# A change to a kernel

A Trainium2 kernel in raw Bass. Each change is traced through the code before it is run; then its result is given, and at the end why.

## The inputs

From the reference program:

~~~python
kernel_name = 'mk_cond_resid_d4_seqx_r4_9c0c0f'
~~~

The reference program's inputs, by name, type and shape:

~~~text
x: float32 [32, 64, 512]
itok_B_1_198: int32 [32]
itok_B_0_3: int32 [32]
itok_B_0_6: int32 [32]
itok_Bx257_0_4111: int32 [32, 257]
itok_B_37_3939: int32 [32]
L0_cond_weights: float32 [200, 64, 64]
L1_cond_W_base: float32 [512, 512]
L1_cond_Wt: float32 [512, 512]
L1_cond_A: float32 [4, 16, 512]
L1_cond_B_w: float32 [4, 512, 16]
L1_cond_Wp: float32 [512, 512]
L1_cond_scaling: float32 [4]
L2_cond_W: float32 [512, 512]
L2_cond_A: float32 [8, 16, 512]
L2_cond_Bm: float32 [8, 512, 16]
L2_cond_scalings: float32 [8]
L3_cond_Wq: float32 [512, 512]
L3_cond_Wk: float32 [256, 512]
L3_cond_Wv: float32 [256, 512]
L3_cond_Wo: float32 [512, 512]
L3_cond_q_norm_scale: float32 [64]
L3_cond_k_norm_scale: float32 [64]
L3_cond_k_blocks: float32 [4112, 4, 16, 64]
L3_cond_v_blocks: float32 [4112, 4, 16, 64]
~~~

## The kernel

This version passes the check below. Parts that the changes do not touch are left out, as marked.

~~~python
from contextlib import ExitStack
import numpy as np
import concourse.bass as bass
from concourse import mybir
F32 = mybir.dt.float32
F32R = mybir.dt.float32r
ARENA = 26880
I32 = mybir.dt.int32
U32 = mybir.dt.uint32
ALU = mybir.AluOpType
ACT = mybir.ActivationFunctionType
AX = mybir.AxisListType
NB, T, D, HD = 32, 64, 512, 64
# ... lines 14 to 21 left out
NCYCLE = NB + 3
# ... lines 23 to 37 left out
NCF = _columns(CF, [("ident", 128), ("band", 320), ("iotac", 256), ("la", 160), ("lb", 160), ("iota16", 16),
# ... lines 39 to 43 left out
def _banks():
    front = [(("d12", 0), 4), (("u12",), 3), (("d12", 1), 5), (("d12", 2), 6), (("d12", 3), 7)]
    front += [(("x1", 0, fc), fc) for fc in range(4)] + [(("u1",), 4), (("vt",), 5), (("v12",), 6), (("vu",), 7)]
    for G in range(NG):
        front += [(("z1", G), 4), (("z2", G), 5)]
        if G == 2:
            front += [(("win",), 6)]
# ... lines 51 to 55 left out
        for p in range(4 * G, 4 * G + 4):
            front += [(("kv", p), 4 + p % 4)]
# ... lines 58 to 63 left out
    turned = [("qt", 0), ("kt", 0, 0), ("kt", 0, 1)]
    outs = [("o", b) for b in range(NB)]
    wide = [("f", p) for p in range(NPAIR)]
    for b in range(NB):
        turned += [("pt", 4 * b), ("pt", 4 * b + 1)]
        if b + 1 < NB:
            turned += [("kt", b + 1, 0), ("kt", b + 1, 1)]
        if b % 2 == 1 and b + 1 < NB:
            turned += [("qt", b // 2 + 1)]
# ... lines 73 to 75 left out
        table[key] = (bank, times[bank])
        times[bank] += 1
    for banks, uses in (((0, 1), score), ((4, 5, 6, 7), turned), ((2,), outs), ((3,), wide)):
        for i, key in enumerate(uses):
            bank = banks[i % len(banks)]
            table[key] = (bank, times[bank])
            times[bank] += 1
    return table
SEMS = (
# ... lines 85 to 91 stand in the diff
    "ci", "cf", "id", "fs", "x", "stage0", "stage1", "stage2", "stage3", "blk", "wt", "at", "wp", "bt", "u2r", "v2r",
    "wb0", "wb1", "wb2", "wb3", "w20", "w21", "w22", "w23", "wqr", "wkr", "wor", "n0", "n1", "nq0", "nq1", "ql0", "ql1", "out0", "out1", "new0", "new1", "new2", "new3",
) + tuple(f"{k}{s}{h}{c}" for k in ("old", "patch") for s in range(RO) for h in range(2) for c in range(2))
def program(nc, X, W0, WB, WT, AT, BT, WP, W2, A2, V2D, WQKV, WO, KV, TBL, CFD, CID, FSD, SCR, SCRQ, out):
    ctx = ExitStack()
    with ctx:
        S = {name: ctx.enter_context(nc.semaphore("s_" + name)) for name in SEMS}
        def sb(name, shape, dt=F32):
            return ctx.enter_context(nc.sbuf_tensor(name, shape, dt))
        psum = [ctx.enter_context(nc.psum_tensor(f"ps{i}", [128, 512], F32)) for i in range(8)]
        PS = _banks()
        def at_(*key):
            return psum[PS[key][0]]
        def bank(*key):
            return S[f"b{PS[key][0]}"]
        def out_of(*key):
            return S[f"b{PS[key][0]}"], PS[key][1] + 1
# ... lines 109 to 120 left out
        ident = c("ident")
# ... lines 122 to 130 left out
        w0i = sb("w0i", [128, 16], I32)
        sq = sb("sq", [128, 2, 512])
        yy = sb("yy", [128, 512])
        t1 = sb("t1", [128, 512])
# ... lines 135 to 137 left out
        nt = sb("nt", [128, 2, 512])
# ... lines 139 to 157 left out
        wkv = halves("wkv", 12288, [128, 4, 512])
# ... lines 159 to 168 left out
        wo = halves("wo", 1024, [128, 4, 512])
# ... lines 170 to 176 left out
        qraw = [place("qrawa", 7680, [128, 512]), place("qrawb", 15872, [128, 512])]
# ... lines 178 to 190 left out
        d1r = slot(1)
        d2r = slot(2)
        last = slot(3).rearrange("p a n -> p (a n)")
        w0 = last[:, 0:1024].rearrange("p (a b n) -> p a b n", a=2, b=4)
# ... lines 195 to 209 left out
        win = tmq[0:32, 1344:1664]
        wine = tmq[0:32, 1664:1984]
        small = sb("small", [128, 160])
        ti = sb("ti", [128, 24], I32)
# ... lines 214 to 223 left out
        tB = small[0:32, 89:105]
        vB = small[0:32, 105:121]
        gB = small[0:32, 121:137]
        VA = sb("VA", [128, 16], F32R)
        ones = sb("ones", [32, 128])
        VB = sb("VB", [32, 16], F32R)
        block = ctx.enter_context(nc.Block())
        PAIRS = range(NPAIR)
        KJ = [("k", p, 8 * (p // 4) + p % 4) for p in PAIRS]
# ... lines 233 to 239 stand in the diff
            return (p, u) if 0 <= p < NPAIR else (None, 0)
        ALL = slice(None)
        def part(t, *ix):
            return tuple(a[ix] for a in t)
        def twice(key):
            return at_(key)[:, 0:256].rearrange("p (a n) -> p a n", n=64).unsqueeze(2).to_broadcast([128, 4, 2, 64])
        @block.tensor
        def _(pe):
            mm, tr = nc.tensor.matmul, nc.tensor.transpose
            def empty(*key):
# ... lines 250 to 252 left out
                return psum[b]
            def three(ps, w, x, start, stop):
                mm(ps, w[1], x[0], start=start, stop=False)
                mm(ps, w[0], x[1], start=False, stop=False)
                return mm(ps, w[0], x[0], start=False, stop=stop)
            def layer0(G):
                pe.wait_ge(S["x"], 16 * (G + 1))
                pe.wait_ge(S["w0"], G + 1)
                for fc in range(4):
                    ps = empty("x1", G, fc)
                    for p in range(4):
                        ins = mm(ps[:, p * 128:(p + 1) * 128], xs[:, p, fc * 128:(fc + 1) * 128], w0[:, G % 2, p, :],
                                 start=True, stop=True)
                    ins.then_inc(S["x1"])
            def factors():
# ... lines 268 to 270 left out
                for i in range(4):
                    for j in range(4):
                        ins = mm(ps[:, i * 64:(i + 1) * 64], wp[:, j, i * 128:(i + 1) * 128], bt[:, j, :],
# ... lines 274 to 278 left out
                for i in range(4):
                    for j in range(4):
                        ins = mm(ps[:, i * 64:(i + 1) * 64], wt[:, j, i * 128:(i + 1) * 128], at[:, j, :],
                                 start=(j == 0), stop=(j == 3))
                ins.then_inc(S["u1"])
            def products():
                for j in range(4):
                    pe.wait_ge(S["d12i"], j + 1)
                    for i in range(4):
                        ps = empty("d12", i) if j == 0 else at_("d12", i)
                        ins = mm(ps[:, :], d1r[:, j, i * 128:i * 128 + 128], d2r[:, j, :], start=(j == 0), stop=(j == 3))
# ... lines 290 to 293 left out
                for i in range(4):
                    C = slice(i * 128, i * 128 + 128)
                    for j in range(4):
                        ins = mm(ps[:, C], d1r[:, j, C], u2r[:, j, :], start=(j == 0), stop=(j == 3))
                ins.then_inc(S["u12"])
            def products_low():
                pe.wait_ge(*out_of("vt"))
                ps = empty("v12")
                for j in range(4):
                    ins = mm(ps[:, :], v1T[:, j, :], d2r[:, j, :], start=(j == 0), stop=(j == 3))
                ins.then_inc(S["v12"])
                ps = empty("vu")
                for j in range(4):
                    ins = mm(ps[:, 0:128], v1T[:, j, :], u2r[:, j, :], start=(j == 0), stop=(j == 3))
                ins.then_inc(S["vu"])
            def ranks(G):
                ps = empty("z1", G)
                if G == 0:
                    pe.wait_ge(*out_of("u1"))
                for k in range(4):
                    pe.wait_ge(*out_of("x1", G, k))
                    ins = three(ps[:, :], part(u1, ALL, k, ALL), part(x1, ALL, k, ALL), k == 0, k == 3)
                ins.then_inc(S["z1"])
                ps = empty("z2", G)
                if G == 0:
                    pe.wait_ge(*out_of("u12"))
                for k in range(4):
                    three(ps[:, :], part(u12, ALL, k, ALL), part(x1, ALL, k, ALL), k == 0, False)
            def ranks_low(G):
                ps = at_("z2", G)
                if G == 0:
                    pe.wait_ge(S["vuc"], 1)
# ... lines 326 to 338 stand in the diff
                if G == 0 and o == 0:
                    pe.wait_ge(S["v12c"], 1)
                mm(ps[:, :], v12[1][:, C], zs[:, :], start=False, stop=False)
                mm(ps[:, :], v12[0][:, C], zs[:, :], start=False, stop=False)
            def second(G, o):
                C = slice(o * 128, o * 128 + 128)
                if o == 0:
                    if G == 0:
                        pe.wait_ge(S["v2c"], 1)
                    pe.wait_ge(S["z2c"], G + 1)
                three(at_("x3", G, o)[:, :], part(v2, ALL, C), part(z2, ALL, ALL), False, True).then_inc(S["x3"])
            def kv(p):
                G = p // 4
                C = slice((p % 4) * 128, (p % 4) * 128 + 128)
                ps = empty("kv", p)
                for k in range(4):
                    if p % 4 == 0:
                        pe.wait_ge(S["x3l"], 4 * G + k + 1)
                    ins = three(ps[:, :], part(x3, ALL, k, C), part(wkv, ALL, k, ALL), k == 0, k == 3)
                ins.then_inc(S["kv"])
# ... lines 359 to 364 left out
            def qt(p):
                pe.wait_ge(S[f"ql{p % 2}"], 16 * (p // 2 + 1))
                ps = empty("qt", p)
                for gp in range(2):
                    for h in range(2):
                        o = ps[:, gp * 256:(gp + 1) * 256].rearrange("p (b h t) -> p h b t", b=2, h=2)[:, h]
                        ins = tr(o, ql[:, p % 2, h * 256 + gp * 128:h * 256 + gp * 128 + 128], ident)
                ins.then_inc(S["qt"])
            def index_old():
                pe.wait_ge(S["rows"], 1)
                ps = empty("io")
                for j in range(2):
                    ins = tr(ps[:, j * 32:(j + 1) * 32], rows[:, j * 128:(j + 1) * 128], c("ident", 0, 32)[:, 0:32])
                ins.then_inc(S["io"])
            def index_spread():
                pe.wait_ge(S["E"], 1)
                ps0 = empty("spA")
                mm(ps0[:, 0:320], ones[:, :], E[:, 0:10, :], start=True, stop=True)
                ps1 = empty("spB")
                mm(ps1[:, 0:352], ones[:, :], E[:, 10:21, :], start=True, stop=True)
                ps = empty("bw")
                mm(ps[:, 0:1], E[:, 16:20, :], ones[:, 0:1], start=True, stop=True)
                mm(ps[0:32, 8:9], E[:, 20, :], ones[:, 0:1], start=True, stop=True).then_inc(S["bw"])
            def index_kill():
                pe.wait_ge(S["cross"], 1)
                ps = empty("kill")
                mm(ps[:, 0:16], CA[:, 0:128], vA, start=True, stop=False)
                mm(ps[:, 0:16], CB[:, 0:128], vB, start=False, stop=True)
                mm(ps[0:32, 16:32], CA[:, 128:160], vA, start=True, stop=False)
                mm(ps[0:32, 16:32], CB[:, 128:160], vB, start=False, stop=True).then_inc(S["kill"])
            def index_win():
                pe.wait_ge(S["alive"], 1)
                ps = empty("win")
# ... lines 398 to 404 stand in the diff
                ps = empty("winT")
# ... lines 406 to 431 stand in the diff
                if G == 0:
                    pe.wait_ge(S["wkv"], 1)
                if G == 1:
                    index_old()
                    index_spread()
                for p in range(4 * G, 4 * G + 4):
                    kv(p)
                    if p == 5:
                        index_kill()
                if G < NG - 1:
                    layer0(G + 1)
                if G == 0:
                    pe.wait_ge(S["wqc"], 1)
                for p in range(4 * G, 4 * G + 4):
                    q(p)
            def keys(b):
# ... lines 448 to 452 left out
                for gp in range(2):
                    ps = empty("kt", b, gp)
                    for c_ in range(2):
                        ins = tr(ps[:, c_ * 128:(c_ + 1) * 128], KVo[:, p % RO, h * 2 + c_, gp * 128:(gp + 1) * 128], ident)
                    if h == 0:
                        ins = tr(ps[:, 256:384], KVn[:, p % 4, gp * 128:(gp + 1) * 128], ident)
                    ins.then_inc(S["kt"])
            def scores(j):
                b, gp = j // 2, j % 2
                p, h = b // 2, b % 2
                if j % 4 == 0:
                    pe.wait_ge(*out_of("qt", p))
                pe.wait_ge(*out_of("kt", b, gp))
                ps = (empty("s", 2 * j), empty("s", 2 * j + 1))
                C = slice(gp * 256 + h * 128, gp * 256 + h * 128 + 128)
                for g2, R in enumerate((slice(0, 64), slice(64, 128))):
                    mm(ps[g2][:, 0:320], qT[R, p % RQ, C], ks[R, p % 2, gp, h * 320:h * 320 + 320], start=True,
                       stop=True).then_inc(S["s"])
            def turn(j):
                a = 64 - 64 * (j // 2 % 2)
                for n in (2 * j, 2 * j + 1):
                    pe.wait_ge(S["exp"], n + 1)
                    ps = empty("pt", n)
                    for c_ in range(3):
                        ins = tr(ps[:, c_ * 128:(c_ + 1) * 128], Pp[:, n % RP, a + c_ * 128:a + c_ * 128 + 128], ident)
                    ins.then_inc(S["pt"])
            def values(j):
                b, gp = j // 2, j % 2
                p, h = b // 2, b % 2
                ps = empty("o", b) if gp == 0 else at_("o", b)
                for n in (2 * j, 2 * j + 1):
                    pe.wait_ge(*out_of("pt", n))
                old_v = [KVo[:, p % RO, h * 2 + c_, 256:512] for c_ in range(2)]
                new_v = [KVn[:, p % 4, 256:512]]
                for c_, val in enumerate(new_v + old_v if h else old_v + new_v):
                    for g2 in range(2):
                        g = 2 * gp + g2
                        ins = mm(ps[g2 * 64:g2 * 64 + 64, gp * 128:gp * 128 + 128], val[:, g * 64:g * 64 + 64],
# ... lines 491 to 493 left out
            def sums(b):
                pe.wait_ge(S["rs"], b + 1)
                ps = at_("o", b)
                for gp in range(2):
                    ins = tr(ps[:, 256 + gp * 128:384 + gp * 128], rs[:, b % 2, gp * 128:gp * 128 + 128], ident)
                ins.then_inc(S["rt"])
            def final(p, k):
                ps = at_("f", p)
                if k == 0:
                    if p == 0:
                        pe.wait_ge(S["wo"], 2)
                    empty("f", p)
                    for j in range(4):
                        mm(ps[:, j * 128:(j + 1) * 128], x3T[:, j, p * 128:(p + 1) * 128], ident, is_transpose=True,
# ... lines 508 to 510 left out
                x = part(wo, ALL, k, ALL)
                for i, j in ((1, 0), (0, 1), (0, 0)):
                    ins = mm(ps[:, :], w[i], x[j], start=False, stop=(k == 3 and i == j), skip_group_check=True)
                if k == 3:
                    ins.then_inc(S["f"])
            qt(0)
            keys(0)
            for b in range(NCYCLE):
                now, past = b < NB, 1 <= b <= NB
                if now:
                    scores(2 * b)
                if past:
                    values(2 * b - 2)
                    values(2 * b - 1)
                if now:
                    scores(2 * b + 1)
                if past:
                    sums(b - 1)
                if now:
# ... lines 530 to 541 stand in the diff
        def _(act):
            copy = nc.scalar.copy
            def x1c(G):
                for fc in range(4):
                    act.wait_ge(S["x1"], 4 * G + fc + 1)
# ... lines 547 to 561 stand in the diff
            def root(kind, p, i):
                act.wait_ge(S["ssum"], i + 1)
                r = ss[:, i % 2, 0:4 if kind == "k" else 8]
                nc.scalar.activation(r, r, ACT.Sqrt, bias=c("eps")).then_inc(S["root"])
            def new_v(p):
                act.wait_ge(S["ky"], p + 1)
                if p >= 2:
                    act.wait_ge(S[f"n{p % 2}"], 16 * (p // 2))
                copy(nt[:, p % 2, 256:512], at_("kv", p)[:, 256:512]).then_inc(bank("kv", p))
            for i in range(4):
                act.wait_ge(S["d12"], i + 1)
                copy(d12[0][:, i, :], at_("d12", i)[:, :]).then_inc(S["d12h"])
            act.wait_ge(S["u12"], 1)
            copy(u12[0][:, :, :].rearrange("p a b -> p (a b)"), at_("u12")[:, :]).then_inc(S["u12h"])
# ... lines 576 to 579 left out
            for k in range(4):
                copy(wkv[0][:, k, :], wkr[:, k, :]).then_inc(S["wkvh"])
# ... lines 582 to 585 left out
            nc.scalar.activation(sc[:, 0, :], sq[:, 0, :], ACT.Sin)
            nc.scalar.activation(sc[:, 1, :], yy[:, :], ACT.Sin).then_inc(S["sincos"])
            act.wait_ge(S["sincos"], 1)
            def split_wo(i):
                act.wait_ge(S["wor"], 16 * (i + 1))
                copy(wo[0][:, 2 * i, :], wor[:, 0, :])
                copy(wo[0][:, 2 * i + 1, :], wor[:, 1, :]).then_inc(S["woh"])
            for G in range(NG):
                for o in range(4):
                    act.wait_ge(S["x3"], 4 * G + o + 1)
                    copy(x3[0][:, o, :], at_("x3", G, o)[:, :])
                    copy(x3T[:, o, G * 512:(G + 1) * 512], at_("x3", G, o)[:, :]).then_inc(bank("x3", G, o))
                square(*KJ[4 * G])
                for p in range(4 * G, 4 * G + 4):
                    root(*KJ[p])
                    if p % 4 < 3:
                        square(*KJ[p + 1])
                    new_v(p)
                if G < NG - 1:
                    x1c(G + 1)
                else:
# ... lines 607 to 618 stand in the diff
                    act.wait_ge(S["s"], 8 * (p - RQ) + 8)
                copy(qT[:, p % RQ, :], at_("qt", p)[:, :]).then_inc(bank("qt", p))
            def kth(b, gp):
                p, h = b // 2, b % 2
                act.wait_ge(S["kt"], 2 * b + gp + 1)
                if p >= 2:
                    act.wait_ge(S["s"], 8 * (p - 2) + 6 + 2 * gp)
                first, last = ((0, 384), (384, 640))[h]
                copy(ks[:, p % 2, gp, first:last], at_("kt", b, gp)[:, 0:last - first]).then_inc(bank("kt", b, gp))
            def turned_p(m):
# ... lines 629 to 632 left out
                copy(PT[:, m % RT, :], at_("pt", m)[:, 0:384]).then_inc(bank("pt", m))
            def exponent(n):
                act.wait_ge(*out_of("s", n))
# ... lines 636 to 641 left out
            def sums_o(b):
                act.wait_ge(S["rt"], b + 1)
                copy(rT[:, b % 2, :], at_("o", b)[:, 256:512]).then_inc(S["rtc"])
            def high_o(b):
                act.wait_ge(*out_of("o", b))
                if b >= 4:
                    act.wait_ge(S["f"], b // 2 - 1)
                copy(oTd[0][:, b // 2 % 2, :, :, b % 2 * 64:b % 2 * 64 + 64],
                     On[:, b % 2, :].rearrange("p (g h t) -> p g h t", g=2, h=2)).then_inc(S["oth"])
            qtc(0)
            kth(0, 0)
# ... lines 653 to 664 stand in the diff
                    exponent(4 * b + 2)
                    turned_p(4 * b)
                    exponent(4 * b + 3)
                if past:
                    high_o(b - 1)
                if b + 1 < NB:
                    kth(b + 1, 0)
                    kth(b + 1, 1)
                if b % 2 == 1 and b + 1 < NB:
# ... lines 674 to 681 stand in the diff
                if u == 1:
                    act.wait_ge(S["f"], p + 1)
                    if p >= 2:
                        act.wait_ge(S[f"out{p % 2}"], 16 * (p // 2))
                    copy(Fo[:, p % 2, :], at_("f", p)[:, :]).then_inc(bank("f", p))
        @block.vector
        def _(dve):
            v = nc.vector
            steps = [0]
            def mark(ins):
                steps[0] += 1
                ins.then_inc(S["vstep"])
                return steps[0]
            def step(ins):
                dve.wait_ge(S["vstep"], mark(ins))
            def lag(ins):
                n = mark(ins)
                yield
                dve.wait_ge(S["vstep"], n)
# ... lines 701 to 719 stand in the diff
            dve.wait_ge(S["cf"], 16)
            dve.wait_ge(S["vstep"], cleared)
            step(v.tensor_copy(rf, ti[:, 1:2]))
            step(v.tensor_scalar(oh, c("iota16", 0, 32), rf[0:32, :], None, ALU.is_equal))
            mark(v.tensor_scalar(mk1[:, :], cint("idx1"), c("e64"), None, ALU.is_equal))
            mark(v.tensor_scalar(mk2[:, :], cint("idx2"), c("e"), None, ALU.is_equal))
            step(v.tensor_scalar(thr[:, :], cint("kvall"), -256.0, BIGC, ALU.add, ALU.mult))
            def blockdiag(G):
                dve.wait_ge(S[f"stage{G}"], 64)
                if G >= 2:
                    dve.wait_ge(S["x1"], 4 * (G - 2) + 4)
                for h in range(2):
                    a = slice(h * 64, h * 64 + 64)
                    idb = c("ident", h * 64, h * 64 + 64)[:, a]
                    ins = v.tensor_tensor(w0[a, G % 2, :, a], stage(G)[a, :, :],
                                          idb.unsqueeze(1).to_broadcast([64, 4, 64]), ALU.add)
                ins.then_inc(S["w0"])
            def low_half(t, ix, src):
                return v.tensor_tensor(t[1][ix], src, t[0][ix], ALU.subtract)
            def x1l(G):
                for fc in range(4):
                    dve.wait_ge(S["x1h"], 4 * G + fc + 1)
                    low_half(x1, (ALL, fc, ALL), at_("x1", G, fc)[:, :]).then_inc(bank("x1", G, fc))
            def lows(high, t, raw):
                for k in range(4):
                    dve.wait_ge(S[high], k + 1)
                    ins = v.tensor_tensor(t[1][:, k, :], raw[:, k, :], t[0][:, k, :], ALU.subtract)
                return ins
            dve.wait_ge(S["fs"], 16)
            for n, nm in enumerate(("qs", "ks")):
                s2 = f(nm).rearrange("p (a b) -> p a b", a=2)
                v.tensor_scalar(gg[:, 2 * n, :, :], s2, 1.0, 8.0, ALU.add, ALU.mult)
                v.tensor_scalar(gg[:, 2 * n + 1, 0, :], s2[:, 1, :], 1.0, -8.0, ALU.add, ALU.mult)
                mark(v.tensor_scalar(gg[:, 2 * n + 1, 1, :], s2[:, 0, :], 1.0, 8.0, ALU.add, ALU.mult))
            def angles():
                ang = t1[:, :].rearrange("p (a d) -> p a d", a=16)
                kvg = t2[:, 0:16]
                yield from lag(v.tensor_copy(kvg, cint("kvtok")))
                yield from lag(v.tensor_scalar(kvg, kvg, c("t"), None, ALU.add))
                yield from lag(v.tensor_tensor(ang, kvg.unsqueeze(2).to_broadcast([128, 16, 32]),
                                               c("inv").unsqueeze(1).to_broadcast([128, 16, 32]), ALU.mult))
                A = t1[:, :]
                n_, m_ = idx[:, :], t2[:, :]
                for dst, off in ((sq[:, 0, :], 0.0), (yy[:, :], 0.25)):
                    yield from lag(v.tensor_scalar(n_, A, float(1.0 / TWO_PI), off, ALU.mult, ALU.add))
                    yield from lag(v.tensor_scalar(m_, n_, MAGIC, None, ALU.add))
                    yield from lag(v.tensor_scalar(n_, m_, -MAGIC, None, ALU.add))
                    yield from lag(v.scalar_tensor_tensor(dst, n_, -C1, A, ALU.mult, ALU.add))
                    yield from lag(v.scalar_tensor_tensor(m_, n_, -C2, dst, ALU.mult, ALU.add))
                    yield from lag(v.scalar_tensor_tensor(dst, n_, -C3, m_, ALU.mult, ALU.add))
                    if off:
                        yield from lag(v.tensor_scalar(dst, dst, float(np.pi / 2), None, ALU.add))
                    yield from lag(v.tensor_scalar(dst, dst, 3.1415925, -3.1415925, ALU.min, ALU.max))
# ... lines 773 to 778 left out
            for i in range(4):
                dve.wait_ge(S["d12h"], i + 1)
                low_half(d12, (ALL, i, ALL), at_("d12", i)[:, :]).then_inc(bank("d12", i))
            dve.wait_ge(S["u12h"], 1)
            v.tensor_tensor(u12[1][:, :, :].rearrange("p a b -> p (a b)"), at_("u12")[:, :],
# ... lines 784 to 794 left out
            v.tensor_tensor(v2[1][:, :], v2r, v2[0][:, :], ALU.subtract).then_inc(S["v2c"])
            def scaled_halves(key, cols, t, sem):
                dve.wait_ge(S[key], 1)
                v.tensor_scalar(t1[:, 0:cols], at_(key)[:, 0:cols], f("s1"), None, ALU.mult).then_inc(bank(key))
                dve.wait_ge(*out_of(key))
                step(v.tensor_copy(t[0][:, :], t1[:, 0:cols]))
                v.tensor_tensor(t[1][:, :], t1[:, 0:cols], t[0][:, :], ALU.subtract).then_inc(S[sem])
                dve.wait_ge(S[sem], 1)
            def cache_rows():
                dve.wait_ge(S["blk"], 16)
                yield from lag(v.tensor_copy(blkf, blk[:, :]))
                yield from lag(v.scalar_tensor_tensor(r336.rearrange("p (i o) -> p i o", o=16),
                                                      blkf.unsqueeze(2).to_broadcast([32, 21, 16]), 16.0,
                                                      c("iota16", 0, 32).unsqueeze(1).to_broadcast([32, 21, 16]), ALU.mult, ALU.add))
                v.tensor_tensor(E, blkf.unsqueeze(2).to_broadcast([32, 21, 32]),
                                c("ident", 0, 32)[:, 0:32].unsqueeze(1).to_broadcast([32, 21, 32]), ALU.mult).then_inc(S["E"])
                yield from lag(v.tensor_scalar(rows, r336[:, 0:256], oh[:, 0:1], None, ALU.mult))
                for k in range(1, 16):
                    yield from lag(v.scalar_tensor_tensor(rows, r336[:, k:k + 256], oh[:, k:k + 1], rows, ALU.mult, ALU.add))
                v.tensor_copy(kvf, rf).then_inc(S["rows"])
            def writers():
                for P, t_, v_, g_, m16, val in ((128, tA, vA, gA, "m16", "val"), (32, tB, vB, gB, "m16b", "valb")):
                    yield from lag(v.tensor_scalar(t_, c("iota16", 0, P), c(m16, 0, P), rf[0:P, :], ALU.add, ALU.subtract))
                    v.tensor_scalar(v_, t_, 0.0, None, ALU.is_ge)
                    yield from lag(v.tensor_scalar(g_, t_, 63.0, None, ALU.is_le))
                    yield from lag(v.tensor_tensor(v_, v_, g_, ALU.mult))
                    yield from lag(v.tensor_scalar(g_, t_, c(val, 0, P), None, ALU.add))
            def match():
                dve.wait_ge(S["bw"], 1)
                v.tensor_copy(bwA, at_("bw")[:, 0:1])
                v.tensor_copy(bwB, at_("bw")[0:32, 8:9]).then_inc(bank("bw"))
                dve.wait_ge(*out_of("bw"))
                a, b_ = at_("spA"), at_("spB")
# ... lines 828 to 833 left out
                dve.wait_ge(*out_of("spB"))
                v.tensor_copy(kvf, rf).then_inc(S["cross"])
            def survive():
                dve.wait_ge(S["kill"], 1)
                ps = at_("kill")
                step(v.tensor_scalar(tA, ps[:, 0:16], 0.0, None, ALU.is_equal))
                v.tensor_scalar(tB, ps[0:32, 16:32], 0.0, None, ALU.is_equal).then_inc(bank("kill"))
                dve.wait_ge(*out_of("kill"))
# ... lines 842 to 845 left out
            def winners():
                yield from lag(v.tensor_scalar(win, w336[:, 0:320], oh[:, 0:1], None, ALU.mult))
                for k in range(1, 16):
                    w = min(320, 336 - k)
                    yield from lag(v.scalar_tensor_tensor(win[:, 0:w], w336[:, k:k + w], oh[:, k:k + 1], win[:, 0:w], ALU.mult,
                                                          ALU.add))
                yield from lag(v.tensor_scalar(wine, win, 0.0, SKIP, ALU.is_equal, ALU.mult))
                v.scalar_tensor_tensor(wine, win, -1.0, wine, ALU.add, ALU.add).then_inc(S["wine"])
            def indices():
                dve.wait_ge(S["winT"], 1)
                ps = at_("winT")
# ... lines 857 to 860 left out
            def masked_rank(s, G, mk):
                dve.wait_ge(S[s], G + 1)
                v.tensor_tensor(t1[:, :].rearrange("p (b t) -> p b t", b=8),
                                at_(s, G)[:, :].rearrange("p (b t) -> p b t", b=8),
                                mk[:, 8 * G:8 * G + 8].unsqueeze(2).to_broadcast([128, 8, 64]), ALU.mult).then_inc(bank(s, G))
                dve.wait_ge(*out_of(s, G))
            def z1c(G):
                masked_rank("z1", G, mk1)
                step(v.tensor_copy(zs[:, :], t1[:, :]))
                v.tensor_tensor(zs[64:128, :], t1[64:128, :], zs[64:128, :], ALU.subtract).then_inc(S["z1c"])
            def z2c(G):
                masked_rank("z2", G, mk2)
                step(v.tensor_copy(z2[0][:, :], t1[:, :]))
                v.tensor_tensor(z2[1][:, :], t1[:, :], z2[0][:, :], ALU.subtract).then_inc(S["z2c"])
            def scaled(nh, src, r):
                w = nh * 64
                return v.tensor_tensor(yy[:, 0:w].rearrange("p (h d) -> p h d", d=64), src[:, 0:w].rearrange("p (h d) -> p h d", d=64),
                                       r.unsqueeze(2).to_broadcast([128, nh, 64]), ALU.mult)
            def reduce(kind, p, i):
                nh = 4 if kind == "k" else 8
                dve.wait_ge(S["sq"], i + 1)
                v.tensor_reduce(ss[:, i % 2, 0:nh], sq[:, i % 2, 0:64 * nh].rearrange("p (h d) -> p h d", d=64), AX.X,
                                ALU.add).then_inc(S["ssum"])
            def scale(kind, p, i):
                nh = 4 if kind == "k" else 8
                r = ss[:, i % 2, 0:nh]
                dve.wait_ge(S["root"], i + 1)
                step(v.reciprocal(r, r))
                if kind == "k":
                    scaled(4, at_("kv", p), r).then_inc(S["ky"])
                    dve.wait_ge(S["ky"], p + 1)
                elif p in LATE:
                    step(scaled(8, qraw[p - 14], r))
                else:
                    scaled(8, at_("q", p), r).then_inc(bank("q", p))
                    dve.wait_ge(*out_of("q", p))
            def rotate_alone(p, i, part_):
                y, o1, o2 = (t[:, :].rearrange("p (h a d) -> p h a d", a=2, d=32) for t in (yy, t1, t2))
                tb = tr_[:, i % RW, :, :, :]
                if part_ == 0:
                    dve.wait_ge(S["tr"], i + 1)
                    v.tensor_tensor(o1, y, tb[:, 0, :, :].unsqueeze(1).to_broadcast([128, 8, 2, 32]), ALU.mult).then_inc(S["straight"])
                if part_ == 1:
                    for a in range(2):
                        ins = v.tensor_tensor(o2[:, :, a, :], y[:, :, 1 - a, :],
                                              tb[:, 1, a, :].unsqueeze(1).to_broadcast([128, 8, 32]), ALU.mult)
                    ins.then_inc(S["crossed"])
                if part_ == 2:
                    add_q(p)
            def rotate_q(kind, p, i):
                dve.wait_ge(S["tr"], i + 1)
                v.tensor_tensor(t1[:, :].rearrange("p (h a d) -> p h a d", a=2, d=32),
                                yy[:, :].rearrange("p (h a d) -> p h a d", a=2, d=32),
                                tr_[:, i % RW, 0, :, :].unsqueeze(1).to_broadcast([128, 8, 2, 32]), ALU.mult).then_inc(S["straight"])
            def add_q(p):
# ... lines 916 to 919 left out
                v.tensor_tensor(nq[:, p % 2, :], t1[:, :], t2[:, :], ALU.add).then_inc(S["qr"])
            def rotate(kind, p, i):
                nh = 4 if kind == "k" else 8
# ... lines 923 to 926 left out
                v.tensor_tensor(t1[:, 0:w].rearrange("p (h a d) -> p h a d", a=2, d=32), y,
# ... lines 928 to 936 left out
                v.tensor_tensor(nt[:, p % 2, 0:256], t1[:, 0:256], t2[:, 0:256], ALU.add).then_inc(S["kr"])
            def lows_wo(i):
                dve.wait_ge(S["woh"], i + 1)
                v.tensor_tensor(wo[1][:, 2 * i, :], wor[:, 0, :], wo[0][:, 2 * i, :], ALU.subtract)
                v.tensor_tensor(wo[1][:, 2 * i + 1, :], wor[:, 1, :], wo[0][:, 2 * i + 1, :], ALU.subtract).then_inc(S["wo"])
            scaled_halves("v12", 512, v12, "v12c")
            scaled_halves("vu", 128, vu, "vuc")
            z1c(0)
            blockdiag(1)
            z2c(0)
            lows("wkvh", wkv, wkr).then_inc(S["wkv"])
            lows("wqh", wq, wqr).then_inc(S["wqc"])
            for G in range(NG):
# ... lines 950 to 953 left out
                if G == 2:
                    dve.wait_ge(S["win"], 1)
                    v.tensor_copy(w336, at_("win")[0:32, 0:336]).then_inc(bank("win"))
                    dve.wait_ge(*out_of("win"))
# ... lines 958 to 961 left out
                if G == 1:
                    dve.wait_ge(S["io"], 1)
                    v.tensor_copy(io[:, :, :].rearrange("p a b -> p (a b)"), at_("io")[:, 0:64]).then_inc(bank("io"))
                    match()
                reduce(*KJ[4 * G])
                for p in range(4 * G, 4 * G + 4):
                    if p % 4 < 3:
                        reduce(*KJ[p + 1])
# ... lines 970 to 973 left out
                if G < NG - 1:
                    x1l(G + 1)
                if G == 0:
                    blockdiag(2)
                    blockdiag(3)
                if G == NG - 1:
                    lows_wo(0)
                    reduce(*QJ[12])
                    for p in (12, 13):
# ... lines 983 to 991 stand in the diff
                    if p % 4 == 3:
                        dve.wait_ge(S["qr"], p)
                        z1c(G + 1)
                    scale(*QJ[p])
                    rotate_q(*QJ[p])
                    if p % 4 < 3:
                        reduce(*QJ[p + 1])
                    add_q(p)
                dve.wait_ge(S["qr"], 4 * G + 4)
                z2c(G + 1)
            masked = {}
            def maskb(b):
                at = 64 * (b % 2)
                masked[b] = mark(v.scalar_tensor_tensor(mask[:, b % 2, at:at + 256], c("iotac"), thr[:, b:b + 1],
                                                        c("band")[:, 0:256], ALU.add, ALU.min))
            maskb(0)
            def masked_scores(j):
                if j == 0:
                    dve.wait_ge(S["mask0"], 1)
                if j % 2 == 0:
                    dve.wait_ge(S["vstep"], masked[j // 2])
                for n in (2 * j, 2 * j + 1):
# ... lines 1014 to 1016 left out
                    v.tensor_tensor_reduce(Sp[:, n % RS, :], at_("s", n)[:, 0:320], mask[:, j // 2 % 2, :],
                                           -0.0625, 3.0e38, ALU.add, ALU.min, nmx[:, n:n + 1]).then_inc(bank("s", n))
            def turned_odd(j):
# ... lines 1020 to 1023 left out
                v.tensor_copy(PT[:, m % RT, :], at_("pt", m)[:, 0:384]).then_inc(bank("pt", m))
            def normed_o(b):
# ... lines 1026 to 1029 left out
                v.tensor_tensor(On[:, b % 2, :], at_("o", b)[:, 0:256], rT[:, b % 2, :], ALU.mult).then_inc(bank("o", b))
# ... lines 1031 to 1041 left out
            for b in range(NB + 1):
                now, past = b < NB, b >= 1
                if now:
                    masked_scores(2 * b)
                if b + 1 < NB:
                    maskb(b + 1)
                if now:
                    masked_scores(2 * b + 1)
                if past:
                    normed_o(b - 1)
                if now:
                    turned_odd(2 * b)
                    over_sums(b)
                if past:
                    low_o(b - 1)
# ... lines 1057 to 1068 stand in the diff
        def _(pool):
            g = nc.gpsimd
            off = bass.IndirectOffsetOnAxis
            def low_x3(G, o):
                pool.wait_ge(*out_of("x3", G, o))
                g.tensor_tensor(x3[1][:, o, :], x3T[:, o, G * 512:(G + 1) * 512], x3[0][:, o, :], ALU.subtract).then_inc(S["x3l"])
            def crossed(kind, p, i):
                y = yy[:, :].rearrange("p (h a d) -> p h a d", a=2, d=32)
                o = t2[:, :].rearrange("p (h a d) -> p h a d", a=2, d=32)
                tb = tr_[:, i % RW, 1, :, :]
                pool.wait_ge(S["tr"], i + 1)
                pool.wait_ge(*out_of("q", p))
# ... lines 1081 to 1083 left out
            def turns(kind, p, i):
                if kind == "q":
# ... lines 1086 to 1089 left out
                for a in range(2):
                    ins = g.tensor_tensor(tr_[:, i % RW, a, :, :], sc[:, 1 - a, 32 * p:32 * p + 32].unsqueeze(1).to_broadcast([128, 2, 32]),
                                          gg[:, (0 if kind == "q" else 2) + a, :, :], ALU.mult)
                ins.then_inc(S["tr"])
            def staged(p):
                G = p // 4
                g.indirect_dma_start(stage(G)[:, p % 4, :], None, W0[:, :],
                                     off(ap=w0i[:, p:p + 1].bitcast(U32), axis=0)).then_inc(S[f"stage{G}"], 16)
            pool.wait_ge(S["w0i"], 1)
            for p in range(4):
                staged(p)
            pool.wait_ge(S["ti"], 1)
            g.indirect_dma_start(blk[:, :], None, TBL[:, :],
                                 off(ap=ti[0:32, 2:3].bitcast(U32), axis=0)).then_inc(S["blk"], 16)
# ... lines 1104 to 1106 left out
            def turn_of(n):
                b, i = divmod(n, 4)
# ... lines 1109 to 1121 left out
            for G in range(NG):
                if G == 3:
                    pool.wait_ge(S["winT"], 1)
                    pool.wait_ge(S["wqc"], 1)
# ... lines 1126 to 1134 left out
                if G == 1:
                    pool.wait_ge(*out_of("io"))
                    pool.wait_ge(S["wkv"], 1)
                    old(0)
                if G == 2:
                    pool.wait_ge(S["x1"], 16)
                    pool.wait_ge(S["v2c"], 1)
                    old(3)
                for i in range(4):
                    turns(*QJ[4 * G + i])
                    if G < NG - 1:
                        crossed(*QJ[4 * G + i])
            pool.wait_ge(*out_of("winT"))
# ... lines 1148 to 1176 left out
        def _(sp):
            d = nc.sync.dma_start
            d(d1r[:, 0, :], WB[:, 0, :]).then_inc(S["wb0"], 16)
            d(d2r[:, 0, :], W2[:, 0, :]).then_inc(S["w20"], 16)
            d(ident, CFD[:, 0:128]).then_inc(S["id"], 16)
            d(ci[:, :], CID[:, :]).then_inc(S["ci"], 16)
            for k in range(1, 4):
                d(d1r[:, k, :], WB[:, k, :]).then_inc(S[f"wb{k}"], 16)
                d(d2r[:, k, :], W2[:, k, :]).then_inc(S[f"w2{k}"], 16)
# ... lines 1186 to 1198 left out
            for G in range(NG):
# ... lines 1200 to 1208 left out
                for p in range(4 * G, 4 * G + 4):
                    sp.wait_ge(S["kr"], p + 1)
                    sp.wait_ge(*out_of("kv", p))
                    d(SCR[p * 128:(p + 1) * 128, :], nt[:, p % 2, :]).then_inc(S[f"n{p % 2}"], 16)
                for p in range(4 * G, min(4 * G + 4, LATE[0])):
                    sp.wait_ge(S["qr"], p + 1)
                    d(SCRQ[p * 128:(p + 1) * 128, :], nq[:, p % 2, :]).then_inc(S[f"nq{p % 2}"], 16)
            def load_q(p):
                if p >= 2:
                    sp.wait_ge(S["qt"], p - 1)
                sp.wait_ge(S[f"nq{p % 2}"], 16 * (p // 2 + 1))
                d(ql[:, p % 2, :], SCRQ[p * 128:(p + 1) * 128, :]).then_inc(S[f"ql{p % 2}"], 16)
            sp.wait_ge(S["wo"], 1)
# ... lines 1222 to 1224 left out
            for p in PAIRS:
                sp.wait_ge(*out_of("f", p))
                d(out[p * 128:(p + 1) * 128, :], Fo[:, p % 2, :]).then_inc(S[f"out{p % 2}"], 16)
                if p in (2, 5):
                    late = LATE[p // 3]
                    sp.wait_ge(S["qr"], late + 1)
                    d(SCRQ[late * 128:(late + 1) * 128, :], nq[:, late % 2, :]).then_inc(S[f"nq{late % 2}"], 16)
# ... lines 1232 to 1235 left out
def _constants():
# ... lines 1237 to 1242 left out
    put("ident", np.eye(128, dtype=np.float32))
# ... lines 1244 to 1246 left out
    m, b = np.divmod(np.arange(160), 32)
# ... lines 1248 to 1265 left out
def _layout(i):
    a = {k: np.asarray(v) for k, v in i.items()}
    cf, cc = _constants()
    cond, i1, i2, kv = (a[k].astype(np.int32) for k in ("itok_B_1_198", "itok_B_0_3", "itok_B_0_6", "itok_B_37_3939"))
# ... lines 1270 to 1276 left out
    put("kvtok", by_pair(kv))
    put("idx1", i1[None, :])
    put("idx2", i2[None, :])
    put("kvall", kv[None, :])
    put("kvw", np.tile(kv, 4)[:, None])
# ... lines 1282 to 1292 left out
    tbl = np.ascontiguousarray(tbl[:, at].reshape(NB * 257, 21))
    Wq = a["L3_cond_Wq"].reshape(4, 2, 64, 512).transpose(1, 0, 2, 3).reshape(512, 512)
    wqkv = np.concatenate([Wq, a["L3_cond_Wk"], a["L3_cond_Wv"]], 0).T
    wo = a["L3_cond_Wo"].T.reshape(2, 2, 2, 64, 512).transpose(0, 2, 1, 3, 4).reshape(512, 512)
# ... lines 1297 to 1299 left out
    return {
# ... lines 1301 to 1311 left out
        "WO": rows(wo),
# ... lines 1313 to 1318 left out
def _build(make, arrays):
    nc = make()
    args = {}
    for name, v in arrays.items():
        args[name] = nc.dram_tensor(f"in_{name}", v.shape, mybir.dt.from_np(v.dtype), kind="ExternalInput").ap()
    args["SCR"] = nc.dram_tensor("scratch", (2048, 512), F32, kind="Internal").ap()
    args["SCRQ"] = nc.dram_tensor("scratch_q", (2048, 512), F32, kind="Internal").ap()
    args["out"] = nc.dram_tensor("out_0_dram", (2048, 512), F32, kind="ExternalOutput").ap()
    program(nc, **args)
    return nc
def kernel(**inputs):
# ... lines 1330 to 1334 left out
    return r.results[0]["out_0_dram"].reshape(NB, T, D)
~~~

## The check

Each version is built for the chip and then run in the instruction-level simulator with its race detector on. The run must end, and the outputs must be finite and agree with the reference within bounds. A version can fail by a data race, a semaphore race, a deadlock, NaN or inf, wrong values, a read of memory that it has not written, or a refusal by the build. The simulator fills memory that was never written with NaN and refuses most reads of bytes that still belong to an earlier tile.

## Change 1, to the kernel above

~~~diff
--- before.py
+++ after.py
@@ -85,7 +85,7 @@
     "x1", "u1", "vt", "d12", "u12", "v12", "vu", "z1", "z2", "x3", "kv", "q", "qt", "io", "bw", "kill", "win", "winT",
     "kt", "s", "pt", "pv", "rt", "f",
     "x1h", "u1h", "d12h", "u12h", "wkvh", "wqh", "sincos", "sq", "root", "woh", "exp", "rtc", "oth",
-    "vstep", "w0i", "ti", "ones", "w0", "d12i", "v12c", "vuc", "wkv", "wqc", "wo", "v2c", "z1c", "z2c",
+    "plain", "vstep", "w0i", "ti", "ones", "w0", "d12i", "v12c", "vuc", "wkv", "wqc", "wo", "v2c", "z1c", "z2c",
     "E", "rows", "cross", "alive", "spread", "wine", "inw", "ang", "ssum", "ky", "turned", "straight", "kr", "qr", "rs", "otl",
     "tr", "x3l", "crossed", "pzero", "mask0",
     "b0", "b1", "b2", "b3", "b4", "b5", "b6", "b7",
@@ -233,7 +233,7 @@
         QJ = [("q", p, 8 * (p // 4) + p % 4 + 4) for p in PAIRS]
         LATE = (14, 15)
         def late_part(b):
-            a, part_ = divmod(b - 2, 6)
+            a, part_ = divmod(b - 2, 4)
             return (LATE[a], part_) if 0 <= a < 2 else (None, 0)
         def pair_out(b):
             p, u = divmod(b - 3, 2)
@@ -326,13 +326,15 @@
                 pe.wait_ge(S["z1c"], G + 1)
                 mm(ps[:, :], vu[1][:, :], zs[:, :], start=False, stop=False)
                 mm(ps[:, :], vu[0][:, :], zs[:, :], start=False, stop=True).then_inc(S["z2"])
-            def dense(G, o):
+            def dense(G, o, beside=()):
                 C = slice(o * 128, o * 128 + 128)
                 if G == 0 and o == 0:
                     pe.wait_ge(*out_of("d12", 3))
                 ps = empty("x3", G, o)
                 for k in range(4):
                     three(ps[:, :], part(d12, ALL, k, C), part(x1, ALL, k, ALL), k == 0, False)
+                    next(beside, None)
+                    next(beside, None)
             def first(G, o):
                 C = slice(o * 128, o * 128 + 128)
                 ps = at_("x3", G, o)
@@ -398,7 +400,9 @@
                 for i in range(21):
                     mm(ps[0:32, i * 16:(i + 1) * 16], MA[:, i * 32:(i + 1) * 32], VA[:, :], start=True, stop=False)
                     ins = mm(ps[0:32, i * 16:(i + 1) * 16], MB[:, i * 32:(i + 1) * 32], VB[:, :], start=False, stop=True)
-                ins.then_inc(S["win"])
+                    if i == 20:
+                        ins.then_inc(S["win"])
+                    yield
             def index_winT():
                 pe.wait_ge(S["wine"], 1)
                 i32 = c("ident", 0, 32)[:, 0:32]
@@ -406,26 +410,28 @@
                 for j in range(2):
                     tr(ps[:, j * 32:(j + 1) * 32], wine[:, j * 128:(j + 1) * 128], i32)
                 tr(ps[0:64, 64:96], wine[:, 256:320], i32).then_inc(S["winT"])
+            pe.wait_ge(S["plain"], 1)
+            for _ in range(3):
+                mm(psum[0][:, :], nt[:, 0, 0:128], nt[:, 0, :], start=True, stop=True)
             products()
             layer0(0)
             factors()
             products_low()
             for G in range(NG):
                 ranks(G)
-                if G == 2:
-                    index_win()
+                beside = iter(index_win() if G == 2 else ())
                 if G == 3:
                     index_winT()
-                dense(G, 0)
-                dense(G, 1)
+                dense(G, 0, beside)
+                dense(G, 1, beside)
                 ranks_low(G)
                 first(G, 0)
                 first(G, 1)
-                dense(G, 2)
+                dense(G, 2, beside)
                 first(G, 2)
                 second(G, 0)
                 second(G, 1)
-                dense(G, 3)
+                dense(G, 3, beside)
                 first(G, 3)
                 second(G, 2)
                 second(G, 3)
@@ -530,12 +536,12 @@
                     turn(2 * b)
                 if b + 1 < NB:
                     keys(b + 1)
-                if b % 2 == 1 and b + 1 < NB:
-                    qt(b // 2 + 1)
                 p, u = pair_out(b)
                 if p is not None:
                     final(p, 2 * u)
                     final(p, 2 * u + 1)
+                if b % 2 == 1 and b + 1 < NB:
+                    qt(b // 2 + 1)
                 if now:
                     turn(2 * b + 1)
         @block.scalar
@@ -547,15 +553,10 @@
                     copy(x1[0][:, fc, :], at_("x1", G, fc)[:, :]).then_inc(S["x1h"])
             def square(kind, p, i):
                 w = 256 if kind == "k" else 512
-                if kind == "q" and p in LATE:
-                    act.wait_ge(*out_of("q", p))
-                    src = qraw[p - 14][:, :]
-                else:
-                    act.wait_ge(S["kv" if kind == "k" else "q"], p + 1)
-                    src = at_("kv" if kind == "k" else "q", p)[:, 0:w]
+                act.wait_ge(S["kv" if kind == "k" else "q"], p + 1)
                 if i >= 2:
                     act.wait_ge(S["ssum"], i - 1)
-                nc.scalar.square(sq[:, i % 2, 0:w], src).then_inc(S["sq"])
+                nc.scalar.square(sq[:, i % 2, 0:w], at_("kv" if kind == "k" else "q", p)[:, 0:w]).then_inc(S["sq"])
             def aside(p):
                 act.wait_ge(S["q"], p + 1)
                 copy(qraw[p - 14][:, :], at_("q", p)[:, :]).then_inc(bank("q", p))
@@ -607,12 +608,11 @@
                     split_wo(0)
                 square(*QJ[4 * G])
                 for p in range(4 * G, 4 * G + 4):
-                    if p in LATE:
-                        aside(p)
-                        continue
                     root(*QJ[p])
-                    if p % 4 < 3 and p + 1 not in LATE:
+                    if p % 4 < 3:
                         square(*QJ[p + 1])
+                        if p + 1 in LATE:
+                            aside(p + 1)
             def qtc(p):
                 act.wait_ge(S["qt"], p + 1)
                 if p >= RQ:
@@ -653,12 +653,9 @@
             kth(0, 1)
             for b in range(NCYCLE):
                 now, past = b < NB, 1 <= b <= NB
-                late, piece = late_part(b)
                 if now:
                     exponent(4 * b)
                     exponent(4 * b + 1)
-                if late and piece == 2:
-                    root(*QJ[late])
                 if past:
                     sums_o(b - 1)
                 if now:
@@ -674,8 +671,6 @@
                     qtc(b // 2 + 1)
                 if b == 1:
                     split_wo(1)
-                if late and piece == 0:
-                    square(*QJ[late])
                 if now:
                     turned_p(4 * b + 2)
                 p, u = pair_out(b)
@@ -701,19 +696,23 @@
             def go(chain, n):
                 for _ in range(n):
                     next(chain, None)
+            v.memset(nt[:, 0, :], 1.0).then_inc(S["plain"])
+            def with_identity(k):
+                o1, o2 = (raw[:, k, k * 128:(k + 1) * 128] for raw in (d1r, d2r))
+                dve.wait_ge(S[f"wb{k}"], 16)
+                v.tensor_tensor(o1, o1, ident, ALU.add)
+                dve.wait_ge(S[f"w2{k}"], 16)
+                v.tensor_tensor(o2, o2, ident, ALU.add).then_inc(S["d12i"])
+            dve.wait_ge(S["id"], 16)
+            with_identity(0)
             dve.wait_ge(S["ci"], 16)
             mark(v.tensor_scalar(w0i[:, :], cint("cond"), 64, None, ALU.mult))
             step(v.tensor_scalar(ti[:, 0:1], cint("kvw"), 4, None, ALU.arith_shift_right))
             mark(v.tensor_scalar(ti[:, 1:2], cint("kvw"), 15, None, ALU.bitwise_and))
             v.tensor_tensor(w0i[:, :], w0i[:, :], cint("c").to_broadcast([128, 16]), ALU.add).then_inc(S["w0i"])
             v.tensor_tensor(ti[:, 2:3], ti[:, 0:1], cint("b257"), ALU.add).then_inc(S["ti"])
-            dve.wait_ge(S["id"], 16)
-            for k in range(4):
-                o1, o2 = (raw[:, k, k * 128:(k + 1) * 128] for raw in (d1r, d2r))
-                dve.wait_ge(S[f"wb{k}"], 16)
-                v.tensor_tensor(o1, o1, ident, ALU.add)
-                dve.wait_ge(S[f"w2{k}"], 16)
-                v.tensor_tensor(o2, o2, ident, ALU.add).then_inc(S["d12i"])
+            for k in range(1, 4):
+                with_identity(k)
                 if k == 1:
                     cleared = mark(v.memset(w0[:, :, :, :], 0.0))
                     v.memset(ones[:, :], 1.0).then_inc(S["ones"])
@@ -983,9 +982,9 @@
                         scale(*QJ[p])
                         rotate_alone(p, QJ[p][2], 0)
                         rotate_alone(p, QJ[p][2], 1)
-                        if p == 12:
-                            reduce(*QJ[13])
+                        reduce(*QJ[p + 1])
                         add_q(p)
+                    reduce(*QJ[15])
                     break
                 reduce(*QJ[4 * G])
                 for p in range(4 * G, 4 * G + 4):
@@ -1057,12 +1056,10 @@
                 if b == 1:
                     lows_wo(1)
                 job, piece = late_part(b)
-                if job and piece == 1:
-                    reduce(*QJ[job])
-                if job and piece == 2:
+                if job and piece == 0:
                     scale(*QJ[job])
-                if job and piece >= 3:
-                    rotate_alone(job, QJ[job][2], piece - 3)
+                if job and piece >= 1:
+                    rotate_alone(job, QJ[job][2], piece - 1)
                 if now:
                     turned_odd(2 * b + 1)
         @block.gpsimd
~~~

### Trace

1. Hunks in order.
- SEMS gains `"plain"`.
- `late_part` divides by 4 instead of 6.
- `dense` takes `beside` and calls `next` twice per k.
- `index_win` becomes a generator of 21 pieces, bank 6, semaphore `win`.
- PE gains three matmuls of `nt[:, 0, :]` into `psum[0]`; `dense` calls pass `beside`.
- `final` goes before `qt` in the cycle.
- ACT: `square` reads PSUM for all p, `aside(p + 1)` follows `square(p + 1)`, and the late `root`/`square` leave the cycle.
- DVE: memset of `nt[:, 0, :]`, `with_identity(0)` first, `reduce` of 14 and 15 before the cycle, and late pieces 0 to 3.

2. Semaphore budget. The printed names come to 120 with `plain`, plus 8·RO for `old`/`patch`. RO is not printed. One more name likely fits.

3. Warm-up matmuls. `v.memset(nt[:, 0, :], 1.0).then_inc(S["plain"])` writes all 512 columns, and PE waits for 1. The operands are F32 [128,128] and [128,512], and the output is one 2 KiB bank, so both are legal. Results are 128.0, finite.
Who reuses bank 0? `("x1", 0, 0)` is its first table key, at time 0. It comes later on the same PE, whose matmuls complete in program order, and starts with `start=True`, which covers all 512 columns in four pieces. The first bank 0 reader waits on `x1`, after that overwrite.
Who overwrites `nt[:, 0, :]`? ACT `new_v(0)` waits `ky`, and DVE's rotate also follows `scale`, which follows `root`, `ssum`, `sq`, `kv`. PE increments `kv` long after the warm-up. Ordered.

4. `with_identity(0)` moves ahead of the `ci` wait. It needs `id`, `wb0`, `w20`; SP issues those three among its first DMAs with no wait before them. `w0i` and `ti` come later, but nothing that feeds the three waits depends on them. `d12i` still counts 0,1,2,3 in order, and `k == 1` still clears `w0` inside the remaining loop.

5. `next(beside, None)` on a tuple would raise a TypeError. Is the default `()` ever used? The four calls pass `iter(...)`, which is an iterator both for `()` and for the generator. Not reached.
Trips at G=2: 4 × 4 × 2 = 32 calls against 21 yields. Calls 1–8 fall in `dense(2,0)`, 9–16 in `dense(2,1)`, 17–21 in `dense(2,2)`, the last at k=2. Piece i=20 executes `then_inc(S["win"])` on call 21. Nothing is left unissued.

6. Does interleaving damage accumulation? The Trainium skill's PSUM page says `first_mm` clears its own 2 KiB bank on the written quadrants. `win` is in bank 6, and each 16-column block is started and stopped within one piece. The open x3 group would be harmed only if x3 also lay in bank 6. The x3 assignment is in left-out lines 51 to 55, so it is not guessed. If x3(2,0), (2,1) or (2,2) followed `win` in bank 6, `empty` would also block; the printed lines show no such assignment.

7. Could the later `win` make a cycle? DVE waits `win` in its G=2 trip. Up to call 21 PE needs: `alive`; bank 6 free for `win`; `z1c` ≥ 3 for `ranks_low(2)` and `first(2, ·)`; and free x3 banks. `z1c(2)` runs in DVE's G=1 trip at p=7, and `z2c(2)` at that trip's end waits `z2` 3, incremented in `ranks_low(2)` before `dense(2,2)`. Must `alive` come before that? Formerly PE waited `alive` before `ranks_low(2)`, so DVE had to give it before finishing `z2c(2)`; the new wait is later than the first three() calls only. `x1l(2)` and the q scales of G=1 are also before it. `second(2,0)`, which needs `z2c` 3, comes after `dense(2,2)`. No cycle on the printed lines.
Readers of MA/MB now run later. The placement lines are left out; Pool's G=3 work waits `winT`, which follows `wine` and so `win`.

8. `final` before `qt`. `turned` rotates banks 4–7 among qt, kt, pt; `f` uses only bank 3. Order within the rotation stays keys, qt, then `pt 4b+2`. At b=2p+3 `final(p,0)` needs F(p-1) copied. ACT does that at the end of cycle 2p+2, before cycle b's `qtc`. Its o data for batch b-2 comes from `high_o` and `low_o` in cycle b-1. For b=7: final(2,0), then qt(4); ACT's copy of F(1) at b=6 needs no `out` wait, as p<2. For b=15: final(6,0), F(5) copied at b=14 after out(3). SP's load of q(4) or q(8) is not behind the moved `final` unless it waits on F(2) or F(6), which would already have blocked the old code: F(2) finishes only at b=8, after qt(4). Closed.

9. Late squares. For p=14, i=30; for p=15, i=31.
ACT: square(12), root(12), square(13), root(13), square(14), aside(14), root(14), square(15), aside(15), root(15).
DVE: reduce(12) makes `ssum` 29; in p=12, reduce(13) makes 30; in p=13, reduce(14) makes 31; after the loop reduce(15) makes 32.
Waits: root(12) 29, root(13) 30, square(14) 29, root(14) 31, square(15) 30, root(15) 32. reduce(14) needs `sq` 31, whose square is issued after root(13), satisfied by 30. No circular wait. The slots of `sq` (0, 1) are reused after reductions 28 and 29, which the waits cover exactly.

10. Is the q bank released before square has read it? `aside` releases it by `copy(...).then_inc(bank("q", p))`, after square on ACT, a strict FIFO. DVE never touches those two banks for late p, so no collision between ACT and DVE arises.

11. The lost `act.wait_ge(*out_of("q", p))`: it ordered the copy into `qraw` before its read. Now the only reader is DVE's `scaled(8, qraw[p - 14], r)`, behind `dve.wait_ge(S["root"], i + 1)`. Root(14) is the 31st and comes after aside(14) on ACT; root(15) is the 32nd and comes after aside(15). That later increment covers the copy. `root` runs in order 31, 32, so counts cannot be met by another increment.

12. `ss` lifetime: slot 0 holds 14 until b=2, slot 1 holds 15 until b=6. reduce(14) overwrites slot 0 after scale(12), whose `scaled` is waited by `out_of("q", 12)`; likewise slot 1 after scale(13). No later reduce exists.

13. Late pieces: b=2..5 give scale, rotate 0, 1, 2 for 14; b=6..9 for 15. `add_q` gives `qr` 15 at b=5 and 16 at b=9. SP waits those after out(2) (copied at b=8) and out(5) (b=14), so both are earlier than before. `yy`, `t1` and `t2` have no printed competing user in the cycle; `crossed` on Pool stops at G=2. `qraw` is read until b=6, sooner than before, so later overwriters are not brought closer. The nq waits of `add_q` are in left-out lines, unchanged.

14. Weighing. No printed line shows a fault. The riskiest access is DVE's read of `qraw` without ACT's old wait, closed by `dve.wait_ge(S["root"], i + 1)` with `aside` ahead of `root`. Remaining doubt lies in the x3 banks and MA/MB placement for the spread-out `index_win`. The forecast is a pass.

Verdict before the run: it passes the check (chance of passing: 85 in 100).

### Result

The version passed the check. It also gave the right result on a Trainium2 chip.

## Why change 1 passed

A near version failed with a data race:

~~~text
RaceCondition: Single-core race (core 0)
WRITE(t1) without proper synchronization with prior op READ(t1) which is PE instruction #3, but this WRITE is only synchronized with PE instructions through #0.
Prior Instruction I-100 :  PE Matmult out=[dt.float32@ps0_set:[[512, 128], [1, 512]]] in=[dt.float32@t1_set:[[512, 128], [1, 512]], dt.float32@t1_set:[[512, 128], [1, 128]]] start_tensor_calc=True stop_tensor_calc=True tile_size=(128, 128) tile_position=(0, 0) 
[cut]
~~~

From that version to this one:

~~~diff
--- before.py
+++ after.py
@@ -413,5 +413,5 @@
             pe.wait_ge(S["plain"], 1)
             for _ in range(3):
-                mm(psum[0][:, :], t1[:, 0:128], t1[:, :], start=True, stop=True)
+                mm(psum[0][:, :], nt[:, 0, 0:128], nt[:, 0, :], start=True, stop=True)
             products()
             layer0(0)
@@ -697,5 +697,5 @@
                 for _ in range(n):
                     next(chain, None)
-            v.memset(t1[:, :], 1.0).then_inc(S["plain"])
+            v.memset(nt[:, 0, :], 1.0).then_inc(S["plain"])
             def with_identity(k):
                 o1, o2 = (raw[:, k, k * 128:(k + 1) * 128] for raw in (d1r, d2r))
~~~

The easiest place to break is the operand of the three warm-up matmuls. DVE fills `nt[:, 0, :]`, PE waits `S["plain"]`, and PE then reads it with no semaphore of its own. The rule, from the race message, is that the next writer of those bytes must be ordered after the last PE read.

For `nt` that order exists. ACT `new_v(0)` waits `ky` 1. DVE reaches `ky`, and later writes `nt[:, p % 2, 0:256]`, only behind `root`, `ssum`, `sq` and PE's `kv`. PE increments `kv` after the warm-up, and the Trainium skill's TensorE page says matmuls complete in program order.

The near version used `t1` in `mm(...)` and `v.memset`. Its message gives a WRITE(t1) synchronised with PE only through #0 against a read by PE #3. The writer is cut off. It is likely the first `ang` operation in `angles()`, since `ang` is a view of `t1` and no printed line makes DVE wait for PE before it; the lines that step the chain are left out.

The 128.0 values in `psum[0]` do no harm: `x1(0, 0)` overwrites all 512 columns on the same PE with `start=True`, and readers wait for `x1`.

The trace in hindsight. The forecast was right. Step 3 decided it: it followed `nt` from the memset to its next writers and closed the order through `kv` and `ky`. Step 14 ranked the `qraw` read as riskier; `root` counts 31 and 32, issued after each `aside` on ACT, do close that one. Recounts agree: 120 printed names, 32 calls against 21 yields with `win` on call 21, `ssum` 29 to 32, late pieces at b=2 to 5 and 6 to 9. Step 6 rested on left-out x3 banks, step 7 on the left-out placement of MA/MB, and step 13 on left-out `add_q` waits. The pass settles these for the checker, and the chip run gave the right result.

To carry over. When dummy warm-up matmuls read a borrowed buffer, find that buffer's next writer and the semaphore chain that puts it after the last PE read; waiting for the fill protects only the first half.
